# A change to a kernel

A Trainium2 kernel in raw Bass. Each change is traced through the code before it is run; then its result is given, and at the end why.

## The inputs

The reference program's inputs, by name, type and shape:

~~~text
x: float32 [2048, 256]
adj: float32 [2048, 2048]
L0_gnn_W_neigh: float32 [256, 256]
L0_gnn_b_neigh: float32 [256]
L0_gnn_W_self: float32 [256, 256]
L0_gnn_b_self: float32 [256]
L0_ffn_Wg: float32 [256, 8]
L0_ffn_bg: float32 [8]
L0_ffn_W1: float32 [8, 256, 1024]
L0_ffn_b1: float32 [8, 1024]
L0_ffn_W2: float32 [8, 1024, 256]
L0_ffn_b2: float32 [8, 256]
~~~

## The kernel

This version passes the check below. Parts that the changes do not touch are left out, as marked.

~~~python
from contextlib import ExitStack
import concourse.bass as bass
from concourse import mybir
F32 = mybir.dt.float32
F32R = mybir.dt.float32r
BF16 = mybir.dt.bfloat16
I32 = mybir.dt.int32
U32 = mybir.dt.uint32
ALU = mybir.AluOpType
ACT = mybir.ActivationFunctionType
AX = mybir.AxisListType
Rows = bass.IndirectOffsetOnAxis
P = 128
EPS = 1e-5
TOPK = 2
SLOT = 2 * P
NOWHERE = float(1 << 20)
def gnn_moe_kernel(nc, x, adj_t, wn_t, ws_t, b_neigh, b_self, wg, bg, w12, b1_t, b2, out):
    N, D = x.shape
    E, F = b1_t.shape[0], b1_t.shape[1] * b1_t.shape[2]
    T = N // P
    DC = D // P
    FC = F // P
    G1 = D + 2
    HALF = N // 2
    WW = DC * F + FC * D
    WCH = WW // 4
    MAIN = 2 * SLOT
    FIXED = E * (MAIN // SLOT)
    EARLY = 2
    SEEN = T - 5
    FIRST_SLOTS = [(h, e) for h in range(MAIN // SLOT) for e in range(EARLY)]
    MORE = (N + SLOT - MAIN) // P
    OVER = max(min(e * MORE, (TOPK * N + EARLY * SLOT - e * MAIN + e * (P - 1)) // P) for e in range(1, E + 1))
    TURNS = (OVER + 1) // 2
    NS = 2 * TURNS + 2
    RING = 4
    RW = D + 4
    TOKEN, DROP, FIRST = D, D + 1, D + 2
    assert T % RING == 0 and T >= 3 * RING and DC == 2 and FC % 2 == 0 and WCH == F
    CAP = N + SLOT + MAIN
    rows = nc.dram_tensor("rows", (E * CAP, RW), F32, kind="Internal").ap()
    with ExitStack() as ctx:
        def sb(name, shape, dt=F32):
            return ctx.enter_context(nc.sbuf_tensor(name, shape, dt))
        def sem(name):
            return ctx.enter_context(nc.semaphore(name))
        def sems(name, n=2):
            return [sem(f"{name}{j}") for j in range(n)]
        ident = sb("ident", [P, P])
        upper = sb("upper", [P, P], BF16)
        wa = sb("wa", [P, 2, WW // 2], F32R)
        ones = sb("ones", [P, P], BF16)
        iota_e = sb("iota_e", [P, E])
        tokens = sb("tokens", [P, T])
        row_no = sb("row_no", [P, MAIN // P])
        wg_sb = sb("wg_sb", [P, DC, E])
        bg_sb = sb("bg_sb", [P, E])
        bias_n = sb("bias_n", [P, D])
        bias_s = sb("bias_s", [P, D])
        bias = sb("bias", [P, D])
        x_sb = sb("x_sb", [P, T, D])
        self_sb = sb("self_sb", [P, T, D])
        stats = sb("stats", [P, T, 6])
        mv = sb("mv", [P, T, 2])
        ln = sb("ln", [P, 4, T])
        hn = sb("hn", [P, 2, D])
        adj_raw = sb("adj_raw", [P, 2, N])
        split = sb("split", [P, max(4 * WW, T * (G1 + D) + 4 * N)], F32R)
        zt = sb("zt", [P, 4 * D], F32R)
        x1 = sb("x1", [P, 2, D])
        xt = sb("xt", [P, D])
        zr = sb("zr", [P, RING, RW])
        ztf = sb("ztf", [P, D])
        sm = sb("sm", [P, 16])
        lg = sb("lg", [P, E])
        top = sb("top", [P, 2, 8])
        top_i = sb("top_i", [P, 2, 8], U32)
        hot = sb("hot", [P, TOPK, E])
        hot_pos = sb("hot_pos", [P, TOPK, E])
        mask = sb("mask", [P, 2, E], BF16)
        others = sb("others", [P, P], BF16)
        first_rows = sb("first_rows", [P, 2 * E], BF16)
        base0 = sb("base0", [P, E])
        eps = sb("eps", [P, 1])
        warm = sb("warm", [P, 2])
        slot_i = sb("slot_i", [P, RING, TOPK], I32)
# ... lines 88 to 90 left out
        more = sb("more", [P, E, MORE])
# ... lines 92 to 128 left out
        g_lo = split[:, T * G1:T * G1 + T * D].rearrange("p (t c) -> p t c", c=D)
        def adj_split(b, part):
            at = T * (G1 + D) + (2 * b + part) * N
            return split[:, at:at + N]
        def w_half(v, part, layer):
            if v == 0 and layer == 0:
                return wa[:, part, :]
            at = T * (G1 + D) + part * (WW // 2) if v == 0 else (2 * part + layer) * (WW // 2)
            return split[:, at:at + WW // 2]
        def w_chunk(v, part, c):
            return w_half(v, part, c // 2)[:, c % 2 * WCH:c % 2 * WCH + WCH]
        gw_raw = y_c[:].rearrange("p b j d -> p (b j d)").rearrange("p (c f) -> p c f", c=DC)
        gw_hi = h_hi[:, 0:FC // 2, :].rearrange("p a t -> p (a t)").rearrange("p (c f) -> p c f", c=DC)
        gw_lo = h_hi[:, FC // 2:FC, :].rearrange("p a t -> p (a t)").rearrange("p (c f) -> p c f", c=DC)
        both = ctx.enter_context(nc.psum_tensor("both", [P, 2, 512], F32))
        bank = [both[:, j, :] for j in range(2)] + [ctx.enter_context(nc.psum_tensor(f"bank{j}", [P, 512], F32)) for j in range(2, 8)]
        x_in = sems("x_in", 4)
        gw_in, bias_in = sem("gw_in"), sem("bias_in")
        consts = sem("consts")
        ones_ready = sem("ones_ready")
        dve_own = sem("dve_own")
        var_all, std_all = sem("var_all"), sem("std_all")
        gw_split = sem("gw_split")
        hn_ready, ht_ps, ht_hi, ht_lo = sem("hn_ready"), sem("ht_ps"), sem("ht_hi"), sem("ht_lo")
        gs_ps, g_hi_ready, g_done = sem("gs_ps"), sem("g_hi_ready"), sem("g_done")
        adj_in = sems("adj_in")
        adj_hi, adj_lo = sem("adj_hi"), sem("adj_lo")
        acc_done, acc_read = sem("acc_done"), sem("acc_read")
        var_ready, std_ready, z_ready = sem("var_ready"), sem("std_ready"), sem("z_ready")
        x1_out = sems("x1_out")
        zt_r_ps, zt_r_sb, logit_ps = sem("zt_r_ps"), sem("zt_r_sb"), sem("logit_ps")
        mask_ready, rank_ps, slot_ready = sem("mask_ready"), sem("rank_ps"), sem("slot_ready")
        route = sem("route")
        hot_used = sem("hot_used")
        tail_ready = sem("tail_ready")
        row_out = [sems(f"row_out{r}_") for r in range(RING)]
        table_own = sem("table_own")
        table_ready = sem("table_ready")
        fill_ready = sem("fill_ready")
        first_fill, fill_out = sem("first_fill"), sem("fill_out")
        gap_ready, past_ready = sem("gap_ready"), sem("past_ready")
        w_in, b_in, row_in = sems("w_in", 4), sems("b_in"), sems("row_in")
        w_hi_ready, w_lo_ready = sem("w_hi_ready"), sem("w_lo_ready")
# ... lines 172 to 174 left out
        y_ps, y_biased, y_ready = sem("y_ps"), sem("y_biased"), sem("y_ready")
        y_added = sems("y_added")
        kept_ready = sem("kept_ready")
        passed = {e: sem(f"passed_{e}") for e in ("sp", "pool", "dve")}
        NQ = FC // 2
        RELUS = [2 + 6 * (q // 2) + 4 * (q % 2) for q in range(NQ)]
        CHOICE = 4
        LN2 = 8
        def chunked(ap, n):
            return ap if n == SLOT else ap.rearrange("p (c t) -> p c t", t=SLOT)[:, :, 0:n]
        def hidden_bank(s, q):
            return bank[2] if isinstance(s, int) and s == 0 and q == NQ - 1 else bank[2 + q]
        def settle(eng, name):
            eng.sem_inc(passed[name], 1)
        def turns_of(eng):
            eng.wait_ge(table_ready, 1)
            return eng.value_load(turns_i[0:1, 0:1], min_val=0, max_val=TURNS)
        with nc.Block() as block:
            @block.sync
            def _(sp):
                x_v = x.rearrange("(t p) d -> p t d", p=P)
                for j in range(4):
                    sp.dma_start(x_sb[:, 4 * j:4 * j + 4, :], x_v[:, 4 * j:4 * j + 4, :]).then_inc(x_in[j], 16)
                sp.dma_start(gw_raw[:, :, 0:D], wn_t.rearrange("(c p) f -> p c f", p=P)).then_inc(gw_in, 16)
                sp.dma_start(gw_raw[:, :, D:2 * D], ws_t.rearrange("(c p) f -> p c f", p=P)).then_inc(gw_in, 16)
                sp.dma_start(bias_n[:], b_neigh[None, :].to_broadcast([P, D])).then_inc(bias_in, 16)
                sp.dma_start(bias_s[:], b_self[None, :].to_broadcast([P, D])).then_inc(bias_in, 16)
                sp.dma_start(wg_sb[:], wg.rearrange("(c p) e -> p c e", p=P)).then_inc(bias_in, 16)
                sp.dma_start(bg_sb[:], bg[None, :].to_broadcast([P, E])).then_inc(bias_in, 16)
                for b in range(2):
                    sp.dma_start(adj_raw[:, b, :], adj_t[b]).then_inc(adj_in[b], 16)
                for c in range(4):
                    sp.dma_start(w_raw[:, c * WCH:c * WCH + WCH], w12[0][:, c * WCH:c * WCH + WCH]).then_inc(w_in[c], 16)
                for e in range(EARLY):
                    sp.dma_start(b1_sb[:, e, :], b1_t[e]).then_inc(b_in[e], 16)
                    sp.dma_start(b2_sb[:, e, :], b2[e:e + 1, :].to_broadcast([P, D])).then_inc(b_in[e], 16)
                sp.wait_ge(consts, 1)
                for e in range(EARLY):
                    sp.dma_start(rows[e * CAP:e * CAP + MAIN, :].rearrange("(j p) w -> p j w", p=P),
                                 zeros[:, None, :].to_broadcast([P, MAIN // P, RW])).then_inc(first_fill, 16)
                for b in range(2):
                    sp.wait_ge(adj_lo, 2 * b + 2)
                    sp.dma_start(adj_raw[:, b, :], adj_t[2 + b]).then_inc(adj_in[b], 16)
                def store(i, b):
                    sp.wait_ge(z_ready, i + 1)
                    sp.dma_start(out[bass.ds(i * P, P), :], x1[:, b, :]).then_inc(x1_out[b], 16)
                with sp.Fori(0, T // 2 - 2) as k:
                    for b in range(2):
                        store(2 * k + b, b)
                        sp.wait_ge(adj_lo, 4 * k + 2 * b + 6)
                        sp.dma_start(adj_raw[:, b, :], adj_t[bass.ds(2 * k + b + 4, 1)].rearrange("a p n -> (a p) n")).then_inc(adj_in[b], 16)
                def load_rows(b, at, n=SLOT):
                    sp.dma_start(zg[:, b, 0:n // P, :], rows[bass.ds(at, n), :].rearrange("(j p) w -> p j w", p=P)).then_inc(row_in[b], 16)
                def fill_after(e):
                    at = sp.value_load(fill_at[0:1, e:e + 1], min_val=0, max_val=E * CAP - MAIN)
                    sp.dma_start(rows[bass.ds(at, MAIN), :].rearrange("(j p) w -> p j w", p=P),
                                 zeros[:, None, :].to_broadcast([P, MAIN // P, RW])).then_inc(fill_out, 16)
                def load_weights(c, v, e):
                    hold(w_lo_ready, 4 * v - 3 + c)
                    cols = slice(c * WCH, c * WCH + WCH)
                    sp.dma_start(w_raw[:, cols], w12[bass.ds(e, 1)].rearrange("a p n -> (a p) n")[:, cols]).then_inc(w_in[c], 16)
                def load_biases(v, e):
                    sp.dma_start(b1_sb[:, v, :], b1_t[bass.ds(e, 1)].rearrange("a p n -> (a p) n")).then_inc(b_in[v], 16)
                    sp.dma_start(b2_sb[:, v, :], b2[bass.ds(e, 1), :].to_broadcast([P, D])).then_inc(b_in[v], 16)
                def first_row(u):
                    return sp.value_load(tab[0:1, 1, bass.ds(u, 1)], min_val=0, max_val=E * CAP - SLOT)
                def expert(u):
                    return sp.value_load(tab[0:1, 0, bass.ds(u, 1)], min_val=0, max_val=E - 1)
                def hold(s, value):
                    sp.wait_ge(s, value)
                    settle(sp, "sp")
                def rows_free(s):
                    hold(zt_ps, s + 1)
                    hold(kept_ready, s + 1)
                    hold(coef_step, 3 * s + 3)
                def main_rows(s):
                    h, e = FIRST_SLOTS[s] if s < len(FIRST_SLOTS) else (s % 2, s // 2)
                    load_rows(s % 2, e * CAP + h * SLOT)
# ... lines 253 to 286 left out
                for e in range(2, E):
# ... lines 288 to 292 left out
                    load_weights(0, e + 2, coming)
                    sp.wait_ge(fill_out, 16 * (e if e + 1 < E else E))
                    rows_free(2 * e)
                    if e + 1 < E:
# ... lines 297 to 329 left out
            def _(pool):
# ... lines 331 to 350 left out
                pool.iota(row_no[:], [[P, MAIN // P]], base=0, channel_multiplier=1, allow_small_or_imprecise_dtypes=True)
                pool.iota(tokens[:], [[P, T]], base=0, channel_multiplier=1, allow_small_or_imprecise_dtypes=True).then_inc(consts, 1)
                pool.wait_ge(consts, 1)
                pool.affine_select(ident[:], ident[:], [[-1, P]], ALU.not_equal, 1.0, base=0, channel_multiplier=1)
# ... lines 355 to 358 left out
                def scatter(i, r, k):
                    pool.wait_ge(tail_ready, i + 1)
                    pool.wait_ge(slot_ready, i + 1)
                    settle(pool, "pool")
                    for c in range(TOPK):
                        pool.indirect_dma_start(rows, Rows(slot_i[:, r, c:c + 1], 0), zr[:, r, :],
                                                None).then_inc(row_out[r][c], 16)
# ... lines 366 to 370 left out
                def keep(b, n, limit):
                    m = limit.shape[-1]
                    pool.wait_ge(row_in[b], 16 * n)
                    pool.tensor_tensor(kept[:, b, None, 0:m], zg[:, b, None, 0:m, TOKEN].bitcast(I32), limit,
                                       ALU.add).then_inc(kept_ready, 1)
                def add(s, b, n, limit, m=2):
                    for j in range(2):
                        pool.wait_ge(y_added[j], 16 * (s if j < m else FIXED))
                    keep(1 - b, n, limit)
                    pool.wait_ge(kept_ready, s + 1)
                    pool.wait_ge(y_ready, 2 * s + 2)
                    settle(pool, "pool")
                    for j in range(m):
                        pool.indirect_dma_start(out, Rows(kept[:, b, j:j + 1], 0), y_c[:, b, j, :], None,
                                                bounds_check=N - 1, oob_is_err=False,
                                                compute_op=ALU.add).then_inc(y_added[j], 16)
                pool.wait_ge(past_ready, 1)
                keep(0, 1, past[:, 0:1, :])
                for s in range(FIXED):
                    if s == FIXED - 1:
                        turns = turns_of(pool)
                    add(s, s % 2, (s + 1) // 2 + 1, past[:, s + 1:s + 2, :] if s < FIXED - 1 else past_u[:, 0:1, :])
                with pool.Fori(0, TURNS) as k:
                    with pool.If(k < turns):
                        for b in range(2):
                            u = 2 * k + b
                            add(u + FIXED, b, k + b + FIXED // 2 + 1, past_u[:, bass.ds(u + 1, 1), :], 1)
            @block.scalar
            def _(act):
                act.wait_ge(ones_ready, 1)
                act.activation(warm[:, 0:1], ones[:, 0:1], ACT.Sqrt)
                act.wait_ge(gw_in, 32)
                act.activation(gw_hi[:], gw_raw[:], ACT.Copy).then_inc(gw_split, 1)
                act.wait_ge(var_all, 1)
                act.activation(ln[:, 1, :], ln[:, 0, :], ACT.Sqrt).then_inc(std_all, 1)
                def rows_high(i, b):
                    act.wait_ge(ht_ps, i + 1)
                    act.activation(zt[:, 2 * D * b:2 * D * b + D], bank[b][:, 0:D], ACT.Copy).then_inc(ht_hi, 1)
                def features_high(i, b):
                    act.wait_ge(gs_ps, i + 1)
                    act.activation(g_hi[:, bass.ds(i, 1), 0:D], bank[2 + b][:, None, 0:D], ACT.Copy).then_inc(g_hi_ready, 1)
                def high(i, b, half, k):
                    act.wait_ge(adj_in[b], 16 * k + 16)
                    cols = slice(half * HALF, half * HALF + HALF)
                    act.activation(adj_split(b, 0)[:, cols], adj_raw[:, b, cols], ACT.Copy).then_inc(adj_hi, 1)
                rows_high(0, 0)
                with act.Fori(0, T // 2 - 1) as k:
                    for b in range(2):
                        rows_high(2 * k + b + 1, 1 - b)
                        features_high(2 * k + b, b)
                rows_high(T - 1, 1)
                for half, i in enumerate((T - 2, T - 1)):
                    high(0, 0, half, 0)
                    features_high(i, i % 2)
                def root(i):
                    act.wait_ge(var_ready, i + 1)
                    act.activation(sm[:, 4:5], mv[:, 0, 1:2], ACT.Sqrt, bias=eps[:]).then_inc(std_ready, 1)
                def logits_in(i):
                    act.wait_ge(zt_r_ps, i + 1)
                    act.activation(ztf[:], bank[6][:, 0:D], ACT.Copy).then_inc(zt_r_sb, 1)
                def tail(i, r, k):
                    b = r % 2
                    act.wait_ge(mask_ready, i + 1)
                    for c in range(TOPK):
                        act.wait_ge(row_out[r][c], 16 * k)
                    act.activation(zr[:, r, TOKEN:TOKEN + 1].bitcast(I32), tokens[:, bass.ds(i, 1)], ACT.Copy)
                    act.activation(zr[:, r, FIRST:FIRST + 1], top_i[:, b, 0:1], ACT.Copy)
                    act.activation(zr[:, r, DROP:DROP + 1], top[:, b, 0:1], ACT.Identity, scale=-1.0,
                                   bias=top[:, b, 1:2]).then_inc(tail_ready, 1)
                for half in range(2):
                    high(1, 1, half, 0)
                for i in range(2):
# ... lines 443 to 447 left out
                    root(i)
                def turn(i, r, k, tailed=True):
                    act.wait_ge(acc_done, i + 1)
                    high(i + 2, r % 2, 0, 2 * k + r // 2 + 1)
                    logits_in(i - 1)
                    high(i + 2, r % 2, 1, 2 * k + r // 2 + 1)
                    root(i)
                    if tailed:
                        tail(i - 2, (r + 2) % RING, k if r >= 2 else k - 1)
# ... lines 457 to 463 left out
                def high_w(v, c, n):
                    act.wait_ge(w_in[c], 16 * n)
                    act.activation(w_chunk(v, 0, c), w_raw[:, c * WCH:c * WCH + WCH], ACT.Copy).then_inc(w_hi_ready, 1)
                def high_z(s, n):
                    act.wait_ge(zt_ps, s + 1)
                    act.activation(chunked(zt[:, 0:2 * D], n), chunked(bank[6][:], n), ACT.Copy).then_inc(zt_hi_ready, 1)
                def drop(s, b, rows_n, n):
                    act.wait_ge(row_in[b], 16 * rows_n)
                    if not isinstance(s, int) or s >= 1:
                        act.wait_ge(coef_step, 3 * s)
                    act.activation(ex[:, 0:n // P], zg[:, b, 0:n // P, DROP], ACT.Exp).then_inc(ex_ready, 1)
                def relu(s, q, v, n):
                    act.wait_ge(hid_ps, NQ * s + q + 1)
                    if not isinstance(s, int) or s > 0 or q >= 2:
                        act.wait_ge(hid_lo, NQ * s + q - 1)
                    for c in range(2):
                        source = hidden_bank(s, q)[:, c * SLOT:c * SLOT + n]
                        bias = b1_sb[:, v, 2 * q + c:2 * q + c + 1]
                        act.activation(h_raw[:, q % 2, c * SLOT:c * SLOT + n], source, ACT.Relu, bias=bias).then_inc(hid_relu, 1)
                        if q % 2:
                            act.activation(h_hi[:, 2 * q + c, 0:n], source, ACT.Relu, bias=bias).then_inc(hid_relu, 1)
                def slot(s, b, v, rows_n, biases_n, chunks, weights_n, n=SLOT):
                    drop(s, b, rows_n, n)
# ... lines 487 to 497 left out
                def results(s, b, m):
                    act.wait_ge(y_biased, s + 1)
                    act.wait_ge(coef_step, 3 * s + 3)
                    if not isinstance(s, int) or s >= 2:
                        act.wait_ge(y_added[0], 16 * s - 16)
                        act.wait_ge(y_added[1], 16 * s - 16 if m == 2 else 16 * FIXED)
                    for j in range(m):
                        act.activation(y_c[:, b, j, :], y_b[:, j * D:j * D + D], ACT.Copy,
                                       scale=coef[:, b, j:j + 1]).then_inc(y_ready, 2 // m)
                def pair(k):
                    for v in range(2):
                        for h in range(2):
                            slot(4 * k + 2 * v + h, h, v, 2 * k + v + 1, k + 1, (2 * h, 2 * h + 1), 2 * k + v + 2)
# ... lines 511 to 536 left out
                high_w(1, 2, 2)
                high_w(1, 3, 2)
                slot(1, 1, 1, 1, 1, (), 0)
                slot(2, 0, 0, 2, 1, (), 0)
                slot(3, 1, 1, 2, 1, (0, 1, 2, 3), 3)
                with act.Fori(1, E // 2) as k:
                    pair(k)
                results(FIXED - 1, 1, 2)
                turns = turns_of(act)
                with act.Fori(0, TURNS) as k:
                    with act.If(k < turns):
                        for b in range(2):
                            slot(2 * k + b + FIXED, b, b, k + FIXED // 2 + 1, k + E // 2 + 1, (0, 1, 2, 3), 2 * k + b + E + 2, P)
                        results(2 * k + FIXED + 1, 1, 1)
            @block.vector
            def _(dve):
                own = [0]
                def link(ins):
                    own[0] += 1
                    ins.then_inc(dve_own, 1)
                    dve.wait_ge(dve_own, own[0])
                for j in range(4):
                    dve.wait_ge(x_in[j], 16)
                    for t in range(4 * j, 4 * j + 4):
                        last = dve.bn_stats(stats[:, t, :], x_sb[:, t, :])
                    if j > 0:
                        for t in range(4 * j - 4, 4 * j):
                            dve.bn_aggr(mv[:, t, :], stats[:, t, :])
                    link(last)
                for t in range(T - 4, T):
                    last = dve.bn_aggr(mv[:, t, :], stats[:, t, :])
                link(last)
                dve.tensor_scalar(ln[:, 0, :], mv[:, :, 1], EPS, None, ALU.add).then_inc(var_all, 1)
                dve.wait_ge(std_all, 1)
                link(dve.reciprocal(ln[:, 1, :], ln[:, 1, :]))
                link(dve.tensor_tensor(ln[:, 2, :], ln[:, 0, :], ln[:, 1, :], ALU.mult))
                link(dve.tensor_tensor(ln[:, 2, :], ln[:, 2, :], ln[:, 1, :], ALU.mult))
                link(dve.tensor_scalar(ln[:, 2, :], ln[:, 2, :], -0.5, 1.5, ALU.mult, ALU.add))
                link(dve.tensor_tensor(ln[:, 3, :], ln[:, 1, :], ln[:, 2, :], ALU.mult))
                def normed(i, b):
                    dve.tensor_scalar(hn[:, b, None, :], x_sb[:, bass.ds(i, 1), :], mv[:, bass.ds(i, 1), 0], ln[:, 3, bass.ds(i, 1)],
                                      ALU.subtract, ALU.mult).then_inc(hn_ready, 1)
                normed(0, 0)
                normed(1, 1)
                dve.wait_ge(gw_split, 1)
                dve.tensor_tensor(gw_lo[:], gw_raw[:], gw_hi[:], ALU.subtract).then_inc(gw_split, 1)
                dve.wait_ge(bias_in, 64)
                link(dve.tensor_tensor(bias[:], bias_n[:], bias_s[:], ALU.add))
                def rows_low(i, b, more=True):
                    dve.wait_ge(ht_hi, i + 1)
                    dve.tensor_tensor(zt[:, 2 * D * b + D:2 * D * b + 2 * D], bank[b][:, 0:D], zt[:, 2 * D * b:2 * D * b + D],
                                      ALU.subtract).then_inc(ht_lo, 1)
                    if more:
                        normed(i + 2, b)
                def features(i, b):
                    dve.wait_ge(g_hi_ready, i + 1)
                    dve.tensor_tensor(g_lo[:, bass.ds(i, 1), :], bank[2 + b][:, None, 0:D], g_hi[:, bass.ds(i, 1), 0:D],
                                      ALU.subtract)
                    dve.tensor_tensor(self_sb[:, bass.ds(i, 1), :], bank[2 + b][:, None, D:2 * D], bias[:, None, :],
                                      ALU.add).then_inc(g_done, 1)
                def low(i, b, half, k):
                    dve.wait_ge(adj_hi, 2 * i + half + 1)
                    cols = slice(half * HALF, half * HALF + HALF)
                    dve.tensor_tensor(adj_split(b, 1)[:, cols], adj_raw[:, b, cols], adj_split(b, 0)[:, cols],
                                      ALU.subtract).then_inc(adj_lo, 1)
                rows_low(0, 0)
                with dve.Fori(0, T // 2 - 2) as k:
                    for b in range(2):
                        rows_low(2 * k + b + 1, 1 - b)
                        features(2 * k + b, b)
                for i in range(T - 4, T):
                    if i + 1 < T:
                        rows_low(i + 1, (i + 1) % 2, more=i + 3 < T)
                    features(i, i % 2)
                    if i == T - 2:
                        low(0, 0, 0, 0)
                first = own[0]
                low(0, 0, 1, 0)
                for half in range(2):
                    low(1, 1, half, 0)
                dve.wait_ge(g_done, T)
                dve.wait_ge(consts, 2)
                def pick(i, b, step):
                    if step > 0:
                        dve.wait_ge(route, CHOICE * i + step)
                    if step == 0:
                        dve.wait_ge(logit_ps, i + 1)
                        dve.tensor_tensor(lg[:], bank[7][:, 0:E], bg_sb[:], ALU.add).then_inc(route, 1)
                    if step == 1:
                        if not isinstance(i, int) or i >= 2:
                            dve.wait_ge(tail_ready, i - 1)
                        settle(dve, "dve")
                        dve.max(top[:, b, :], lg[:]).then_inc(route, 1)
                    if step == 2:
                        settle(dve, "dve")
                        dve.max_index(top_i[:, b, :], top[:, b, :], lg[:]).then_inc(route, 1)
# ... lines 633 to 635 left out
                    if step == 4:
                        dve.tensor_tensor(mask[:, b, :], hot[:, 0, :], hot[:, 1, :], ALU.add).then_inc(mask_ready, 1)
                tn = [0]
                def tlink(ins):
                    tn[0] += 1
                    ins.then_inc(table_own, 1)
                    dve.wait_ge(table_own, tn[0])
                def place(i, r, k, step):
                    if step == 0:
                        dve.wait_ge(rank_ps, i + 1)
                        if isinstance(i, int) and i == SEEN - 1:
                            tlink(dve.tensor_copy(seen[:], bank[5][:, E:E + EARLY]))
                            tlink(dve.tensor_scalar(soon[:], seen[:], float(SLOT), None, ALU.min))
                            dve.tensor_scalar(gap[0:1, 0:EARLY], soon[0:1, :], -1.0, float(SLOT), ALU.mult, ALU.add).then_inc(gap_ready, 1)
                        dve.tensor_tensor(hot_pos[:], hot[:], bank[5][:, None, 0:E].to_broadcast([P, TOPK, E]),
                                          ALU.mult).then_inc(hot_used, 1)
                    if step == 1:
                        if not isinstance(i, int) or i >= RING:
# ... lines 654 to 656 left out
                        with nc.allow_low_precision(reason="row numbers, exact in float32 and as integers"):
                            dve.tensor_reduce(slot_i[:, r, :], hot_pos[:], AX.X, ALU.add).then_inc(slot_ready, 1)
                def turn(i, r, k4, choose=True, placed=True, lows=True):
                    b, k = r % 2, 2 * k4 + r // 2
                    def after(n, plain=False):
                        dve.wait_ge(dve_own, LN2 * i + first + n)
                        if plain:
                            settle(dve, "dve")
                    def placing(step):
                        place(i - 3, (r + 1) % RING, k4 if r == 3 else k4 - 1, step)
                    dve.wait_ge(acc_done, i + 1)
                    dve.tensor_scalar(sm[:, 0:1], bank[b][:, D:D + 1], EPS, None, ALU.add).then_inc(dve_own, 1)
                    if placed:
                        placing(0)
                    after(1)
                    dve.reciprocal(sm[:, 1:2], sm[:, 0:1]).then_inc(dve_own, 1)
                    if choose:
                        pick(i - 2, b, 0)
                    after(2)
                    dve.scalar_tensor_tensor(out=xt[:, None, :], in0=bank[b][:, None, 0:D], scalar=sm[:, 1:2],
                                             in1=self_sb[:, bass.ds(i, 1), :], op0=ALU.mult, op1=ALU.add).then_inc(acc_read, 1)
                    if placed:
                        placing(1)
# ... lines 680 to 683 left out
                    dve.scalar_tensor_tensor(out=x1[:, b, None, :], in0=xt[:, None, :], scalar=0.0, in1=x_sb[:, bass.ds(i, 1), :],
                                             op0=ALU.max, op1=ALU.add).then_inc(dve_own, 1)
                    if choose:
                        pick(i - 2, b, 2)
# ... lines 688 to 691 left out
                    after(3)
                    dve.bn_stats(stats[:, 0, :], x1[:, b, :]).then_inc(dve_own, 1)
                    if choose:
                        pick(i - 2, b, 3)
                    after(4, plain=True)
                    dve.bn_aggr(mv[:, 0, :], stats[:, 0, :]).then_inc(var_ready, 1)
                    if choose:
                        pick(i - 2, b, 4)
# ... lines 700 to 703 left out
                    dve.wait_ge(std_ready, i + 1)
                    dve.reciprocal(sm[:, 5:6], sm[:, 4:5]).then_inc(dve_own, 1)
                    after(5)
                    dve.scalar_tensor_tensor(out=sm[:, 6:7], in0=sm[:, 5:6], scalar=-0.5, in1=sm[:, 5:6],
                                             op0=ALU.mult, op1=ALU.mult).then_inc(dve_own, 1)
                    after(6)
                    dve.scalar_tensor_tensor(out=sm[:, 7:8], in0=mv[:, 0, 1:2], scalar=EPS, in1=sm[:, 6:7],
                                             op0=ALU.add, op1=ALU.mult).then_inc(dve_own, 1)
                    after(7)
                    dve.scalar_tensor_tensor(out=sm[:, 8:9], in0=sm[:, 7:8], scalar=1.5, in1=sm[:, 5:6],
                                             op0=ALU.add, op1=ALU.mult).then_inc(dve_own, 1)
                    after(8)
                    if not isinstance(i, int) or i >= RING:
                        for c in range(TOPK):
                            dve.wait_ge(row_out[r][c], 16 * k4)
                    dve.tensor_scalar(zr[:, r, 0:D], x1[:, b, :], mv[:, 0, 0:1], sm[:, 8:9], ALU.subtract,
                                      ALU.mult).then_inc(z_ready, 1)
                for i in range(RING):
                    turn(i, i, 0, choose=i >= 2, placed=i >= 3)
# ... lines 723 to 725 left out
                def counts():
# ... lines 727 to 736 left out
                    tlink(dve.tensor_tensor(past_f[:, 2 * EARLY:FIXED, :].rearrange("p (e h) j -> p e (h j)", h=2),
                                            row_no[:, None, :].to_broadcast([P, E - EARLY, MAIN // P]),
                                            cnt[:, EARLY:E, None].to_broadcast([P, E - EARLY, MAIN // P]), ALU.is_ge))
                    dve.tensor_scalar(past[:], past_f[:], NOWHERE, None, ALU.mult).then_inc(past_ready, 1)
                def units():
                    def over(ap):
                        return ap[:, None, :].to_broadcast([P, NS, E])
# ... lines 744 to 769 left out
                    dve.tensor_copy(tab[:, 1, :], tab_f[:, 5, :])
                    dve.tensor_scalar(past_u[:, :, 0], past_uf[:], NOWHERE, None, ALU.mult).then_inc(table_ready, 1)
                def low_w(v, c, w):
                    dve.wait_ge(w_hi_ready, 4 * w + c + 1)
                    dve.tensor_tensor(w_chunk(v, 1, c), w_raw[:, c * WCH:c * WCH + WCH], w_chunk(v, 0, c),
                                      ALU.subtract).then_inc(w_lo_ready, 1)
                def low_z(s, n):
                    dve.wait_ge(zt_hi_ready, s + 1)
                    dve.tensor_tensor(chunked(zt[:, 2 * D:4 * D], n), chunked(bank[6][:], n), chunked(zt[:, 0:2 * D], n),
                                      ALU.subtract).then_inc(zt_lo_ready, 1)
                def coefs(s, b, expert, n):
                    m = n // P
                    dve.wait_ge(ex_ready, s + 1)
                    if not isinstance(s, int) or s >= 2:
                        dve.wait_ge(y_ready, 2 * s - 2)
                    dve.scalar_tensor_tensor(out=num[:, 0:m], in0=zg[:, b, 0:m, FIRST], scalar=expert, in1=ex[:, 0:m],
                                             op0=ALU.is_equal, op1=ALU.max)
                    dve.tensor_scalar(den[:, 0:m], ex[:, 0:m], 1.0, None, ALU.add).then_inc(coef_step, 1)
                    dve.wait_ge(coef_step, 3 * s + 1)
                    dve.reciprocal(den[:, 0:m], den[:, 0:m]).then_inc(coef_step, 1)
                    dve.wait_ge(coef_step, 3 * s + 2)
                    dve.tensor_tensor(coef[:, b, 0:m], den[:, 0:m], num[:, 0:m], ALU.mult).then_inc(coef_step, 1)
                def hidden(s, q, n):
                    dve.wait_ge(hid_relu, RELUS[-1] * s + RELUS[q])
                    raw = chunked(h_raw[:, q % 2, :], n)
                    hi, lo = (chunked(h[:, 2 * q:2 * q + 2, :].rearrange("p a t -> p (a t)"), n) for h in (h_hi, h_lo))
                    if q % 2 == 0:
                        dve.tensor_copy(hi, raw).then_inc(hid_hi, 1)
                        dve.wait_ge(hid_hi, NQ // 2 * s + q // 2 + 1)
                    dve.tensor_tensor(lo, raw, hi, ALU.subtract).then_inc(hid_lo, 1)
                def biased(s, v, n):
                    m = n // P
                    dve.wait_ge(y_ps, s + 1)
                    if not isinstance(s, int) or s >= 1:
                        dve.wait_ge(y_ready, 2 * s)
                    dve.tensor_tensor(y_b[:, 0:m * D].rearrange("p (j d) -> p j d", j=m), both[:, 0:m, 0:D],
                                      b2_sb[:, v, None, :].to_broadcast([P, m, D]), ALU.add).then_inc(y_biased, 1)
                def slot(s, b, v, chunks, w, expert, n=SLOT):
                    coefs(s, b, expert, n)
                    for c in chunks[0:1]:
                        low_w(1 - v, c, w)
                    for q in range(NQ):
                        hidden(s, q, n)
                    low_z(s + 1, n)
                    for c in chunks[1:]:
                        low_w(1 - v, c, w)
                    if isinstance(s, int) and s == 1:
                        units()
                    biased(s, v, n)
                def pair(k):
                    for v in range(2):
                        for h in range(2):
                            slot(4 * k + 2 * v + h, h, v, (2 * h, 2 * h + 1), 2 * k + v + 1, iota_e[:, bass.ds(2 * k + v, 1)])
# ... lines 823 to 828 left out
                def placed(i):
                    for step in range(2):
                        place(i, i % RING, i // RING, step)
                def picked(i):
                    for step in range(5):
                        pick(i, i % 2, step)
# ... lines 835 to 863 left out
            def _(pe):
                pe.wait_ge(consts, 2)
                def rows_t(i, b):
                    pe.wait_ge(hn_ready, i + 1)
                    if not isinstance(i, int) or i >= 2:
                        pe.wait_ge(ht_lo, i - 1)
                    for c in range(DC):
                        last = pe.transpose(bank[b][:, c * P:c * P + P], hn[:, b, c * P:c * P + P], ident[:])
                    last.then_inc(ht_ps, 1)
                def products(out_ap, terms):
                    for n, (o, w, m) in enumerate(terms):
                        last = pe.matmul(o, w, m, start=(n == 0), stop=(n == len(terms) - 1), skip_group_check=True)
                    return last
                def features(i, b):
                    pe.wait_ge(ht_lo, i + 1)
                    if not isinstance(i, int) or i >= 2:
                        pe.wait_ge(g_done, i - 1)
                    hi, lo = zt[:, 2 * D * b:2 * D * b + D], zt[:, 2 * D * b + D:2 * D * b + 2 * D]
                    terms = []
                    for c in range(DC):
                        cc = slice(c * P, c * P + P)
                        terms += [(bank[2 + b][:], hi[:, cc], gw_hi[:, c, :]), (bank[2 + b][:], hi[:, cc], gw_lo[:, c, :]),
                                  (bank[2 + b][:], lo[:, cc], gw_hi[:, c, :])]
                    products(None, terms).then_inc(gs_ps, 1)
                rows_t(0, 0)
                rows_t(1, 1)
                pe.wait_ge(gw_split, 2)
                for i in range(2):
                    features(i, i)
# ... lines 893 to 899 left out
                def aggregate(b, j0, j1):
                    hi, lo = adj_split(b, 0), adj_split(b, 1)
                    for j in range(j0, j1):
                        jj = slice(j * P, j * P + P)
                        pe.matmul(bank[b][:, 0:G1], hi[:, jj], g_hi[:, j, :], start=(j == 0), stop=False, skip_group_check=True)
                        pe.matmul(bank[b][:, 0:D], hi[:, jj], g_lo[:, j, :], start=False, stop=False, skip_group_check=True)
                        last = pe.matmul(bank[b][:, 0:G1], lo[:, jj], g_hi[:, j, :], start=False, stop=(j == T - 1),
                                         skip_group_check=True)
                    return last
                def transpose_z(i, r):
                    pe.wait_ge(z_ready, i + 1)
                    if not isinstance(i, int) or i >= 1:
                        pe.wait_ge(zt_r_sb, i)
                    for c in range(DC):
                        last = pe.transpose(bank[6][:, c * P:c * P + P], zr[:, r, c * P:c * P + P], ident[:])
                    last.then_inc(zt_r_ps, 1)
                def logits(i):
                    pe.wait_ge(zt_r_sb, i + 1)
                    if not isinstance(i, int) or i >= 1:
                        pe.wait_ge(route, CHOICE * i - CHOICE + 1)
                    for c in range(DC):
                        last = pe.matmul(bank[7][:, 0:E], ztf[:, c * P:c * P + P], wg_sb[:, c, :], start=(c == 0), stop=(c == DC - 1))
                    last.then_inc(logit_ps, 1)
                def ranks(i, b):
                    if isinstance(i, int) and i == 0:
# ... lines 925 to 933 left out
                    pe.matmul(bank[5][:, 0:E], upper[:], mask[:, b, :], start=False, stop=True,
                              skip_group_check=True).then_inc(rank_ps, 1)
                def transpose_slot(s, b, n, m=2):
                    pe.wait_ge(row_in[b], 16 * n)
                    if not isinstance(s, int) or s >= 1:
                        pe.wait_ge(zt_lo_ready, s)
                    for j in range(m):
                        for c in range(DC):
                            last = pe.transpose(bank[6][:, c * SLOT + j * P:c * SLOT + j * P + P], zg[:, b, j, c * P:c * P + P], ident[:])
                    last.then_inc(zt_ps, 1)
                def tile(i, r, back=3, first=False):
                    b = r % 2
# ... lines 946 to 973 left out
                def hidden(s, q, v, n):
                    z_hi, z_lo = zt[:, 0:2 * D], zt[:, 2 * D:4 * D]
                    w_hi, w_lo = w_half(v, 0, 0), w_half(v, 1, 0)
                    for c in range(2):
                        o = hidden_bank(s, q)[:, c * SLOT:c * SLOT + n]
                        terms = []
                        for d in range(DC):
                            f = slice(d * F + (2 * q + c) * P, d * F + (2 * q + c) * P + P)
                            t = slice(d * SLOT, d * SLOT + n)
                            terms += [(o, w_hi[:, f], z_hi[:, t]), (o, w_hi[:, f], z_lo[:, t]), (o, w_lo[:, f], z_hi[:, t])]
                        last = products(o, terms)
                    last.then_inc(hid_ps, 1)
                def second(s, c, v, n):
                    w_hi, w_lo = w_half(v, 0, 1), w_half(v, 1, 1)
                    if c % 2 == 0:
                        pe.wait_ge(hid_lo, NQ * s + c // 2 + 1)
                    d = slice(c * D, c * D + D)
                    for j in range(n // P):
                        o = bank[j][:, 0:D]
                        t = slice(j * P, j * P + P)
                        pe.matmul(o, h_hi[:, c, t], w_hi[:, d], start=(c == 0), stop=False, skip_group_check=True)
                        pe.matmul(o, h_hi[:, c, t], w_lo[:, d], start=False, stop=False, skip_group_check=True)
                        last = pe.matmul(o, h_lo[:, c, t], w_hi[:, d], start=False, stop=(c == FC - 1), skip_group_check=True)
                    return last
# ... lines 998 to 1012 left out
                for c in range(FC):
# ... lines 1014 to 1017 left out
                    last = second(0, c, 0, SLOT)
                last.then_inc(y_ps, 1)
                ranks(T - 1, 1)
                pe.wait_ge(hot_used, T)
                pe.matmul(bank[5][:, 0:E], others[:], mask[:, 1, :], start=False, stop=True,
                          skip_group_check=True).then_inc(rank_ps, 1)
                def slot(s, b, v, w, next_rows, n=SLOT):
                    pe.wait_ge(zt_lo_ready, s + 1)
# ... lines 1026 to 1040 left out
                def pair(k):
                    for v in range(2):
                        for h in range(2):
                            slot(4 * k + 2 * v + h, h, v, 2 * k + v, 2 * k + v + h + 1)
# ... lines 1045 to 1054 left out
def kernel(x, adj, L0_gnn_W_neigh, L0_gnn_b_neigh, L0_gnn_W_self, L0_gnn_b_self, L0_ffn_Wg, L0_ffn_bg,
# ... lines 1056 to 1078 left out
    for name, a in arrays.items():
        arrays[name] = a = np.ascontiguousarray(a)
        args[name] = nc.dram_tensor(name, a.shape, mybir.dt.from_np(a.dtype), kind="ExternalInput").ap()
    out = nc.dram_tensor("out", x.shape, F32, kind="ExternalOutput").ap()
# ... lines 1083 to 1085 left out
~~~

## The check

Each version is built for the chip and then run in the instruction-level simulator with its race detector on. The run must end, and the outputs must be finite and agree with the reference within bounds. A version can fail by a data race, a semaphore race, a deadlock, NaN or inf, wrong values, a read of memory that it has not written, or a refusal by the build. The simulator fills memory that was never written with NaN and refuses most reads of bytes that still belong to an earlier tile.

## Change 1, to the kernel above

~~~diff
--- before.py
+++ after.py
@@ -63,7 +63,7 @@
         self_sb = sb("self_sb", [P, T, D])
         stats = sb("stats", [P, T, 6])
         mv = sb("mv", [P, T, 2])
-        ln = sb("ln", [P, 4, T])
+        ln = sb("ln", [P, 6, T])
         hn = sb("hn", [P, 2, D])
         adj_raw = sb("adj_raw", [P, 2, N])
         split = sb("split", [P, max(4 * WW, T * (G1 + D) + 4 * N)], F32R)
@@ -147,7 +147,7 @@
         consts = sem("consts")
         ones_ready = sem("ones_ready")
         dve_own = sem("dve_own")
-        var_all, std_all = sem("var_all"), sem("std_all")
+        var_all, std_all, ln_ready = sem("var_all"), sem("std_all"), sem("ln_ready")
         gw_split = sem("gw_split")
         hn_ready, ht_ps, ht_hi, ht_lo = sem("hn_ready"), sem("ht_ps"), sem("ht_hi"), sem("ht_lo")
         gs_ps, g_hi_ready, g_done = sem("gs_ps"), sem("g_hi_ready"), sem("g_done")
@@ -193,10 +193,13 @@
             @block.sync
             def _(sp):
                 x_v = x.rearrange("(t p) d -> p t d", p=P)
-                for j in range(4):
+                def load_x(j):
                     sp.dma_start(x_sb[:, 4 * j:4 * j + 4, :], x_v[:, 4 * j:4 * j + 4, :]).then_inc(x_in[j], 16)
+                load_x(0)
                 sp.dma_start(gw_raw[:, :, 0:D], wn_t.rearrange("(c p) f -> p c f", p=P)).then_inc(gw_in, 16)
                 sp.dma_start(gw_raw[:, :, D:2 * D], ws_t.rearrange("(c p) f -> p c f", p=P)).then_inc(gw_in, 16)
+                for j in range(1, 4):
+                    load_x(j)
                 sp.dma_start(bias_n[:], b_neigh[None, :].to_broadcast([P, D])).then_inc(bias_in, 16)
                 sp.dma_start(bias_s[:], b_self[None, :].to_broadcast([P, D])).then_inc(bias_in, 16)
                 sp.dma_start(wg_sb[:], wg.rearrange("(c p) e -> p c e", p=P)).then_inc(bias_in, 16)
@@ -399,10 +402,17 @@
             def _(act):
                 act.wait_ge(ones_ready, 1)
                 act.activation(warm[:, 0:1], ones[:, 0:1], ACT.Sqrt)
+                def root_of(j):
+                    act.wait_ge(var_all, j + 1)
+                    act.activation(ln[:, 1, 4 * j:4 * j + 4], ln[:, 0, 4 * j:4 * j + 4], ACT.Sqrt).then_inc(std_all, 1)
+                def normed(i):
+                    if i % 4 == 0:
+                        act.wait_ge(ln_ready, i // 4 + 1)
+                    act.activation(hn[:, i % 2, None, :], x_sb[:, i:i + 1, :], ACT.Identity, scale=ln[:, 4, i:i + 1],
+                                   bias=ln[:, 5, i:i + 1]).then_inc(hn_ready, 1)
+                root_of(0)
                 act.wait_ge(gw_in, 32)
                 act.activation(gw_hi[:], gw_raw[:], ACT.Copy).then_inc(gw_split, 1)
-                act.wait_ge(var_all, 1)
-                act.activation(ln[:, 1, :], ln[:, 0, :], ACT.Sqrt).then_inc(std_all, 1)
                 def rows_high(i, b):
                     act.wait_ge(ht_ps, i + 1)
                     act.activation(zt[:, 2 * D * b:2 * D * b + D], bank[b][:, 0:D], ACT.Copy).then_inc(ht_hi, 1)
@@ -413,11 +423,18 @@
                     act.wait_ge(adj_in[b], 16 * k + 16)
                     cols = slice(half * HALF, half * HALF + HALF)
                     act.activation(adj_split(b, 0)[:, cols], adj_raw[:, b, cols], ACT.Copy).then_inc(adj_hi, 1)
+                normed(0)
+                normed(1)
                 rows_high(0, 0)
-                with act.Fori(0, T // 2 - 1) as k:
-                    for b in range(2):
-                        rows_high(2 * k + b + 1, 1 - b)
-                        features_high(2 * k + b, b)
+                normed(2)
+                root_of(1)
+                for i in range(T - 2):
+                    rows_high(i + 1, 1 - i % 2)
+                    if i + 3 < T:
+                        normed(i + 3)
+                    features_high(i, i % 2)
+                    if i in (4, 8):
+                        root_of(i // 4 + 1)
                 rows_high(T - 1, 1)
                 for half, i in enumerate((T - 2, T - 1)):
                     high(0, 0, half, 0)
@@ -555,39 +572,30 @@
                     own[0] += 1
                     ins.then_inc(dve_own, 1)
                     dve.wait_ge(dve_own, own[0])
-                for j in range(4):
-                    dve.wait_ge(x_in[j], 16)
-                    for t in range(4 * j, 4 * j + 4):
-                        last = dve.bn_stats(stats[:, t, :], x_sb[:, t, :])
-                    if j > 0:
-                        for t in range(4 * j - 4, 4 * j):
-                            dve.bn_aggr(mv[:, t, :], stats[:, t, :])
-                    link(last)
-                for t in range(T - 4, T):
+                def moments(t):
+                    if t % 4 == 0:
+                        dve.wait_ge(x_in[t // 4], 16)
+                    link(dve.bn_stats(stats[:, t, :], x_sb[:, t, :]))
                     last = dve.bn_aggr(mv[:, t, :], stats[:, t, :])
-                link(last)
-                dve.tensor_scalar(ln[:, 0, :], mv[:, :, 1], EPS, None, ALU.add).then_inc(var_all, 1)
-                dve.wait_ge(std_all, 1)
-                link(dve.reciprocal(ln[:, 1, :], ln[:, 1, :]))
-                link(dve.tensor_tensor(ln[:, 2, :], ln[:, 0, :], ln[:, 1, :], ALU.mult))
-                link(dve.tensor_tensor(ln[:, 2, :], ln[:, 2, :], ln[:, 1, :], ALU.mult))
-                link(dve.tensor_scalar(ln[:, 2, :], ln[:, 2, :], -0.5, 1.5, ALU.mult, ALU.add))
-                link(dve.tensor_tensor(ln[:, 3, :], ln[:, 1, :], ln[:, 2, :], ALU.mult))
-                def normed(i, b):
-                    dve.tensor_scalar(hn[:, b, None, :], x_sb[:, bass.ds(i, 1), :], mv[:, bass.ds(i, 1), 0], ln[:, 3, bass.ds(i, 1)],
-                                      ALU.subtract, ALU.mult).then_inc(hn_ready, 1)
-                normed(0, 0)
-                normed(1, 1)
-                dve.wait_ge(gw_split, 1)
-                dve.tensor_tensor(gw_lo[:], gw_raw[:], gw_hi[:], ALU.subtract).then_inc(gw_split, 1)
-                dve.wait_ge(bias_in, 64)
-                link(dve.tensor_tensor(bias[:], bias_n[:], bias_s[:], ALU.add))
-                def rows_low(i, b, more=True):
+                    if t % 4 == 3:
+                        link(last)
+                        q = slice(t - 3, t + 1)
+                        dve.tensor_scalar(ln[:, 0, q], mv[:, q, 1], EPS, None, ALU.add).then_inc(var_all, 1)
+                def norms(j):
+                    q = slice(4 * j, 4 * j + 4)
+                    dve.wait_ge(std_all, j + 1)
+                    link(dve.reciprocal(ln[:, 1, q], ln[:, 1, q]))
+                    link(dve.scalar_tensor_tensor(out=ln[:, 2, q], in0=ln[:, 1, q], scalar=-0.5, in1=ln[:, 1, q],
+                                                  op0=ALU.mult, op1=ALU.mult))
+                    link(dve.tensor_tensor(ln[:, 3, q], ln[:, 2, q], ln[:, 0, q], ALU.mult))
+                    link(dve.scalar_tensor_tensor(out=ln[:, 4, q], in0=ln[:, 3, q], scalar=1.5, in1=ln[:, 1, q],
+                                                  op0=ALU.add, op1=ALU.mult))
+                    dve.scalar_tensor_tensor(out=ln[:, 5, q], in0=mv[:, q, 0], scalar=-1.0, in1=ln[:, 4, q],
+                                             op0=ALU.mult, op1=ALU.mult).then_inc(ln_ready, 1)
+                def rows_low(i, b):
                     dve.wait_ge(ht_hi, i + 1)
                     dve.tensor_tensor(zt[:, 2 * D * b + D:2 * D * b + 2 * D], bank[b][:, 0:D], zt[:, 2 * D * b:2 * D * b + D],
                                       ALU.subtract).then_inc(ht_lo, 1)
-                    if more:
-                        normed(i + 2, b)
                 def features(i, b):
                     dve.wait_ge(g_hi_ready, i + 1)
                     dve.tensor_tensor(g_lo[:, bass.ds(i, 1), :], bank[2 + b][:, None, 0:D], g_hi[:, bass.ds(i, 1), 0:D],
@@ -599,15 +607,28 @@
                     cols = slice(half * HALF, half * HALF + HALF)
                     dve.tensor_tensor(adj_split(b, 1)[:, cols], adj_raw[:, b, cols], adj_split(b, 0)[:, cols],
                                       ALU.subtract).then_inc(adj_lo, 1)
+                for t in range(4):
+                    moments(t)
+                norms(0)
+                dve.wait_ge(gw_split, 1)
+                dve.tensor_tensor(gw_lo[:], gw_raw[:], gw_hi[:], ALU.subtract).then_inc(gw_split, 1)
+                moments(4)
+                moments(5)
                 rows_low(0, 0)
-                with dve.Fori(0, T // 2 - 2) as k:
-                    for b in range(2):
-                        rows_low(2 * k + b + 1, 1 - b)
-                        features(2 * k + b, b)
-                for i in range(T - 4, T):
-                    if i + 1 < T:
-                        rows_low(i + 1, (i + 1) % 2, more=i + 3 < T)
+                moments(6)
+                moments(7)
+                dve.wait_ge(bias_in, 64)
+                link(dve.tensor_tensor(bias[:], bias_n[:], bias_s[:], ALU.add))
+                rows_low(1, 1)
+                norms(1)
+                for i in range(T):
                     features(i, i % 2)
+                    if i + 2 < T:
+                        rows_low(i + 2, i % 2)
+                    if 0 < i < 5 or 5 < i < 9:
+                        moments(i + 7 if i < 5 else i + 6)
+                    if i in (5, 9):
+                        norms(i // 4 + 1)
                     if i == T - 2:
                         low(0, 0, 0, 0)
                 first = own[0]
~~~

### Trace

1. The hunks in order.
 - `ln` grows from 4 to 6 rows of T.
 - Semaphore `ln_ready` is added.
 - SP queues `load_x(0)`, then the two `gw_raw` loads, then `load_x(1..3)`, on the same semaphores `x_in[j]` and `gw_in`.
 - ACT gains `root_of(j)` (ln rows 0 to 1, `var_all`, `std_all`) and `normed(i)` (x_sb to hn, rows 4 and 5 of ln, `ln_ready`, `hn_ready`). Its Fori over rows becomes an unrolled loop.
 - DVE gains `moments(t)` and `norms(j)`, and `normed` leaves it. `rows_low` loses `more`.
 - The DVE main loop becomes `features(i)`, `rows_low(i + 2)`, then moments or norms at some i.

2. The value of T. The loads cover `x_sb[:, 4*j:4*j+4]` for j 0 to 3. The passing code aggregates tiles 0 to 11 in that loop and `range(T - 4, T)` after it, which covers everything only with T = 16. T = 16 is used below.

3. Size and operands. `ln` grows by 2*16*4 = 128 bytes per partition, which is small. The ACTIVATE computes func(scale*in + bias) and takes [P, 1] pointer operands, as the Trainium skill states in "ScalarE: Activation LUTs"; `ln[:, 4, i:i+1]` and `ln[:, 5, i:i+1]` are such operands. The form is legal.

4. Arithmetic of `norms`. With r the reciprocal of std, row 2 = -0.5*r*r, row 3 = row 2 * (var+eps), row 4 = (row 3 + 1.5)*r, row 5 = -mean*row 4. Then x*row4 + row5 is the normalised row. Each step is linked before the next, and row 5 reads row 4 after its link. Values are right.

5. Are the moments ordered? `link(dve.bn_stats(...))` waits before `bn_aggr`. The bn_aggr of t%4==3 is linked before `ln[:, 0, q]` is computed, and the earlier aggregates precede later linked instructions in the strict FIFO. ACT waits `var_all >= j+1` before reading row 0. x_sb reaches ACT through DVE's wait on `x_in` and then `ln_ready`. Closed.

6. Is hn overwritten while PE reads it? `normed(i + 3)` follows `rows_high(i + 1)`, which waits `ht_ps >= i+2`. That is the transpose of tile i+1, the same parity as i+3. `normed(2)` follows `rows_high(0)`, with `ht_ps >= 1`. Closed.

7. Startup by hand. DVE: moments(0..3) make var_all = 1. ACT `root_of(0)` makes std_all = 1. `norms(0)` makes ln_ready = 1. ACT copies gw_hi (gw_split 1), DVE makes gw_lo (2). ACT runs normed(0), normed(1), then rows_high(0) after PE's transpose. DVE runs moments(4), moments(5), rows_low(0), moments(6), moments(7), so var_all = 2. ACT, having run normed(2), passes `root_of(1)` and std_all = 2. ACT rows_high(1) allows DVE rows_low(1), and `norms(1)` makes ln_ready = 2. No cycle here.

8. First trips. ACT i=0: rows_high(1), normed(3), features_high(0). ACT i=1: rows_high(2), `normed(4)` waits `ln_ready >= 2`, which `norms(1)` met before the DVE loop; then features_high(1). DVE i=0: features(0) needs g_hi_ready 1, and rows_low(2) needs ht_hi 3 from ACT i=1. PE's steady loop is left out, but its printed helpers wait on hn_ready, ht_lo and g_done, which these trips supply. DVE i=1 to 4 also runs moments(8) to moments(11), so var_all = 3 during i=4.

9. Middle trip, ACT i=4: rows_high(5), normed(7), features_high(4), then `root_of(2)` waits `var_all >= 3`. DVE i=4 has features(4) satisfied, but `rows_low(6)` waits `ht_hi >= 7` before `moments(11)`. ht_hi 7 is produced by rows_high(6), which is in ACT i=5, after `root_of(2)`. So ACT waits for moments(11), DVE waits for rows_high(6), and moments(11) stands behind rows_low(6). This is a cycle already at i=4.

10. Does anything break it? `var_all` is incremented only in `moments` at t%4==3: t = 3, 7, 11. `moments(11)` is called at i = 4 (i+7) and after `rows_low(i + 2, i % 2)` in the body. `ht_hi` is incremented only in `rows_high`; before ACT's root_of(2), rows_high(0..5) have run, giving 6. DVE `rows_low(6)` needs i+1 = 7. Neither semaphore has another source in the printed code, and PE cannot raise either one.

11. Further on, were that passed: ACT i=5 runs `normed(8)`, which waits `ln_ready >= 3`, ahead of `features_high(5)`. DVE i=5 runs `features(5)`, waiting `g_hi_ready >= 6`, ahead of `norms(2)`, which raises ln_ready to 3. That is a second cycle.

12. Coverage of tiles. `0 < i < 5` gives moments 8 to 11. `5 < i < 9` gives 12, 13, 14. Nothing calls moments(15), so var_all stops at 3, while `root_of(3)` at ACT i=8 waits for 4. A third unsatisfiable wait, independent of the ordering.

13. The remaining places. The SP reorder only changes issue order and each destination keeps its semaphore count. `first = own[0]` is read after all links are issued, so `LN2 * i + first + n` is consistent. In the rest of the DVE hunk, bank reads stay behind `ht_hi` and `g_hi_ready`. No race is found ahead of the stall.

14. Weighing. The stall of step 9 depends on no timing: ACT sits at var_all >= 3 and DVE at ht_hi >= 7, on every schedule. Steps 11 and 12 would hang it as well. The forecast is a deadlock, found by the simulator stopping.

Verdict before the run: it deadlocks (chance of passing: 2 in 100).

### Result

The version deadlocked.

~~~text
DeadlockException: Deadlock detected!
simulate(): machine quiescent with 29 timeline(s) still parked — deadlock:
  core 0 I-1316: parked on SemWait { wait: SyncWait { sync_type: semaphore, id: 109, ant_name: Some("var_all"), wait_mode: sem_ge_imm, wait_value: Some(3), wait_reg: None }, receive_overhead_ns: 8 }
  core 0 I-2290: parked on SemWait { wait: SyncWait { sync_type: semaphore, id: 115, ant_name: Some("ht_hi"), wait_mode: sem_ge_imm, wait_value: Some(7), wait_reg: None }, receive_overhead_ns: 7 }
[cut]
~~~

## Trying a fix

Step 9 found it: `var_all` parked at 3 is ACT's `root_of(2)`, `ht_hi` parked at 7 is DVE's `rows_low(6)`; the message is cut after these. Steps 11 and 12 name the slips behind it. Moments must start one trip sooner, reach tile 15, and norms follow at trips 4 and 8.

~~~diff
--- before.py
+++ after.py
@@ -626,7 +626,7 @@
                     if i + 2 < T:
                         rows_low(i + 2, i % 2)
-                    if 0 < i < 5 or 5 < i < 9:
-                        moments(i + 7 if i < 5 else i + 6)
-                    if i in (5, 9):
+                    if i < T - 8:
+                        moments(i + 8)
+                    if i in (4, 8):
                         norms(i // 4 + 1)
                     if i == T - 2:
~~~

`moments(11)` and `moments(15)` now end DVE trips 3 and 7, behind `rows_low(5)` and `rows_low(9)`, whose `rows_high` precede ACT's `root_of(2)` and `root_of(3)`. `norms(2)` and `norms(3)` follow `rows_low(6)` and `rows_low(10)`, before the features that wait behind `normed(8)` and `normed(12)`. All 16 tiles are covered and `first` counts every link. The left-out steady loop of PE is the main risk, with any race the stall hid; both look small. Chance of passing: 88 in 100.

The patched version passed the check.

The pass confirms that the DVE loop no longer stalls and bears out the forecast; the patched version was not run on a chip. The patch cures the fault and keeps the per-tile interleaving, and the only waits it adds are those inside the missing call `moments(15)`; its two moved ranges were not tested apart. "Moments must start one trip sooner" is too strong: between `features(4)` and `rows_low(6)` also serves for `moments(11)`, and the top of trip 5 for `norms(2)`.

## Why change 1 failed

The rule comes from the code: each engine passes its waits in program order, so the producer of a count may not stand behind a wait that needs the consumer's later work. Before the change DVE raised `var_all` once, after all moments and ahead of both loops, and ran `normed` itself, so ACT's wait on `var_all` stood ahead of its loop.

On a chip (not run) the same semaphore waits could never be met. The Trainium skill's "Debugging Trainium Hangs" names unsatisfiable waits as a cause of hangs.

The trace in hindsight. The forecast of a deadlock was right. Step 9 decided it, with step 10 ruling out another producer. One sentence is false as a statement of what runs: the end of step 8, which has `moments(11)` run and `var_all` reach 3 during i = 4. Step 9 corrects it. Steps 11 and 12 hold when recounted, but the first stall masked both, so neither was seen in a run. The patched version has neither: `norms(2)` ends DVE trip 4, before `features(5)`, and `moments(i + 8)` under `if i < T - 8:` covers tiles 8 to 15. Step 8 left PE's unprinted loop open; the patched version completes with it.

To carry over. When per-tile work is interleaved into loops on two engines that feed each other, write out, for a middle trip of each kind that the conditions select, the semaphore count each engine has produced before each wait. Then list the indices the new range conditions call, to see that every tile is covered.
